# A change to a kernel

A Trainium2 kernel in Tile for eight cores. Each change is traced through the code before it is run; then its result is given, and at the end why.

## The inputs

From the reference program:

~~~python
kernel_name = 'mk_vit_tower_d1_tok_img1024_r4_b50127'
~~~

The reference program's inputs, by name, type and shape, before any split over the cores:

~~~text
x: bfloat16 [64, 3, 96, 96]
L0_tok_W: bfloat16 [256, 768]
L0_tok_b: bfloat16 [256]
L0_tok_class_token: bfloat16 [1, 1, 256]
L0_tok_pos_embedding: bfloat16 [1, 37, 256]
L0_attn_Wq: bfloat16 [256, 256]
L0_attn_bq: bfloat16 [256]
L0_attn_Wk: bfloat16 [256, 256]
L0_attn_bk: bfloat16 [256]
L0_attn_Wv: bfloat16 [256, 256]
L0_attn_bv: bfloat16 [256]
L0_attn_Wo: bfloat16 [256, 256]
L0_attn_bo: bfloat16 [256]
L0_attn_R: bfloat16 [16, 16]
L0_ffn_rms_w: bfloat16 [256]
L0_ffn_gate_w: bfloat16 [8, 256]
L0_ffn_W1: bfloat16 [8, 256, 1024]
L0_ffn_b1: bfloat16 [8, 1024]
L0_ffn_W2: bfloat16 [8, 1024, 256]
L0_ffn_b2: bfloat16 [8, 256]
~~~

## The kernel

This version passes the check below.

~~~python
import numpy as np
import ml_dtypes
import concourse.bass as bass
from concourse import mybir
from concourse.libnrt import ArmIdentity, get_dma_mask_from_physical
F32 = mybir.dt.float32
FR = mybir.dt.float32r
BF = mybir.dt.bfloat16
F16 = mybir.dt.float16
I32 = mybir.dt.int32
ALU = mybir.AluOpType
ACT = mybir.ActivationFunctionType
AX = mybir.AxisListType
ENG = mybir.EngineType
PSUM = bass.MemoryType.PSUM
NB = 8
S = 38
T = NB * S
GR = [(0, 3), (3, 3), (6, 2)]
E = 8
CAP = 296
def input_shard_spec():
    return {"x": (("core_a", "core_b", "hbm"), None, None, None)}
def _consts():
    bf = ml_dtypes.bfloat16
    i = np.arange(128)
    c1 = np.eye(128, dtype=np.float32).astype(bf)
    c = np.zeros((128, 4 * 128), np.float32)
    c[:, 0:128] = (i[:, None] // 16) == (i[None, :] // 16)
    c[:, 128:256] = i[:, None] < i[None, :]
    for t in range(114):
        n = t % S
        if n < 37:
            c[n, 256 + t] = 1
            c[37, 256 + t] = n > 0
            c[38, 256 + t] = n == 0
    c[0:16, 384:512] = np.arange(16)[:, None] == (i[None, :] % 16)
    f = np.zeros((128, 168), np.float32)
    for t in range(114):
        f[t, t // S] = (t % S) < 37
        f[t, 3] = (t % S) < 37
    f[:, 4] = 1e-5
    f[:, 5] = 1e-11
    f[:, 6] = 1e-8
    f[:, 7] = i
    f[:, 8] = i + 128
    f[:, 9] = i + 256
    for g, (_, nb) in enumerate(GR):
        f[:, 10 + g] = np.where((i < nb * S) & (i % S < 37), -1e20, 1e20)
    f[:, 16:144] = np.eye(128)
    f[:, 144:168] = np.arange(24) % 8 != 0
    iota = np.broadcast_to(np.arange(CAP, dtype=np.float16), (128, CAP)).copy()
    return c1, c.astype(bf), f, iota
def kernel(tc, ins, outs):
    nc = tc.nc
    out = outs[0]
    c1_d, c2_d, cf_d, io_d = _consts()
    c1_d = nc.inline_tensor(c1_d, name="c1_c")
    c2_d = nc.inline_tensor(c2_d, name="c2_c")
    cf_d = nc.inline_tensor(cf_d, name="cf_c")
    io_d = nc.inline_tensor(io_d, name="io_c")
    V, A, P, G = nc.vector, nc.scalar, nc.tensor, nc.gpsimd
    SP = nc.sync
    from contextlib import ExitStack
    st = ExitStack()
    with st:
        sb = st.enter_context(tc.tile_pool(name="sb", bufs=1))
        wk = st.enter_context(tc.tile_pool(name="wk", bufs=3))
        x = ins["x"]
        xsb = [sb.tile([72, 16 * 96], BF, name=f"x{g}", tag="x3", bufs=6) for g in range(2)]
        wt_sb = sb.tile([128, 2, 768], BF, name="wt_sb", tag="x3", bufs=6)
        wa = {n: sb.tile([128, 2, 256], BF, name=f"w{n}_sb") for n in "qkvo"}
        idt = sb.tile([128, 128], BF, name="idt")
        c2 = sb.tile([128, 512], BF, name="c2")
        cf = sb.tile([128, 168], F32, name="cf")
        iota = sb.tile([128, CAP], F16, name="iota")
        p39 = sb.tile([128, 256], BF, name="p39")
        b6 = sb.tile([6, 128], BF, name="b6")
        rms8 = sb.tile([8, 256], BF, name="rms8")
        r16 = sb.tile([16, 16], BF, name="r16")
        rows = sb.tile([128, 2, 256], BF, name="rows")
        gw = sb.tile([8, 256], BF, name="gw")
        b2 = sb.tile([128, 256], BF, name="b2")
        ohT = sb.tile([128, T], BF, name="ohT")
        b1 = sb.tile([128, 1024], BF, name="b1")
        w1 = [sb.tile([128, 2, 1024], BF, name=f"w1_{e}") for e in range(E)]
        w2 = [sb.tile([128, 8, 256], BF, name=f"w2_{e}") for e in range(E)]
        wz = sb.tile([128, 256], BF, name="wz")
        for t in (wz, p39, rows, b2):
            V.memset(t[:], 0.0)
        def ldx(g):
            SP.dma_start(out=xsb[g][:], in_=x[4 * g:4 * g + 4].rearrange("b c (gh ph) w -> (b c gh) (ph w)", ph=16))
        def ldw(eng, n):
            eng.dma_start(out=wa[n][:], in_=ins[f"L0_attn_W{n}"][:, :].rearrange("(t p) k -> p t k", p=128))
        A.dma_start(out=idt[:], in_=c1_d[:, :])
        ldx(0)
        ldx(1)
        A.dma_start(out=wt_sb[:], in_=ins["L0_tok_W"][:, :].rearrange("(t p) k -> p t k", p=128))
        A.preload_act_table_set("natural_log_exp_and_others")
        SP.dma_start(out=c2[:], in_=c2_d[:, :])
        ldw(SP, "k")
        SP.dma_start(out=p39[0:37, :], in_=ins["L0_tok_pos_embedding"][0])
        ldw(SP, "q")
        SP.dma_start(out=cf[:], in_=cf_d[:, :])
        ldw(SP, "v")
        ldw(SP, "o")
        G.dma_start(out=p39[37:38, :], in_=ins["L0_tok_b"][:].unsqueeze(0))
        G.dma_start(out=p39[38:39, :], in_=ins["L0_tok_class_token"][0])
        G.dma_start(out=b6[0:2, :], in_=ins["L0_attn_bq"][:].rearrange("(t p) -> t p", p=128))
        G.dma_start(out=b6[2:4, :], in_=ins["L0_attn_bk"][:].rearrange("(t p) -> t p", p=128))
        G.dma_start(out=r16[:], in_=ins["L0_attn_R"][:, :])
        G.dma_start(out=b6[4:6, :], in_=ins["L0_ffn_rms_w"][:].rearrange("(t p) -> t p", p=128))
        pt = sb.tile([128, 2, 3, T], BF, name="pt")
        ptz = pt[:].rearrange("p h c (b s) -> p (h c b) s", s=S)
        V.memset(ptz[:, :, 0:1], 0.0)
        V.memset(ptz[:, :, 37:38], 0.0)
        ones = sb.tile([128, 128], BF, name="ones")
        V.memset(ones[:], 1.0)
        onesf = sb.tile([128, 8], F32, name="onesf")
        V.memset(onesf[:], 1.0)
        G.dma_start(out=rows[0:1, 0, :], in_=ins["L0_attn_bv"][:].unsqueeze(0))
        G.dma_start(out=rows[0:1, 1, :], in_=ins["L0_attn_bo"][:].unsqueeze(0))
        G.dma_start(out=gw[:], in_=ins["L0_ffn_gate_w"][:, :])
        G.dma_start(out=rms8[:], in_=ins["L0_ffn_rms_w"][:].unsqueeze(0).to_broadcast([8, 256]))
        G.dma_start(out=iota[:], in_=io_d[:, :])
        G.dma_start(out=b2[0:8, :], in_=ins["L0_ffn_b2"][:, :])
        G.memset(b1[:], 0.0)
        G.dma_start(out=b1[0:8, :], in_=ins["L0_ffn_b1"][:, :])
        for e in range(E):
            SP.dma_start(out=w1[e][:], in_=ins["L0_ffn_W1"][e].rearrange("(t p) f -> p t f", p=128))
            SP.dma_start(out=w2[e][:], in_=ins["L0_ffn_W2"][e].rearrange("(t p) d -> p t d", p=128))
        idb = idt[:]
        blk = c2[:, 0:128]
        tri = c2[:, 128:256]
        e39 = c2[:, 256:384]
        rep = c2[0:16, 384:512]
        idf = cf[:, 16:144]
        bdn = sb.tile([128, 128], FR, name="bdn")
        bd1 = sb.tile([128, 128], FR, name="bd1")
        idr = sb.tile([128, 128], FR, name="idr")
        xh = sb.tile([128, 3, 256], BF, name="xh")
        G.tensor_scalar(bdn[:], blk, -1.0 / 32.0, None, op0=ALU.mult)
        G.tensor_copy(bd1[:], blk)
        G.memset(xh[96:128, 0:2, :], 0.0)
        G.memset(xh[64:128, 2, :], 0.0)
        G.tensor_copy(idr[:], idf)
        h2 = sb.tile([128, 3, 256], F32, name="h2")
        G.memset(h2[96:128, 0:2, :], 0.0)
        G.memset(h2[64:128, 2, :], 0.0)
        psF = st.enter_context(tc.tile_pool(name="psF", bufs=1, space=PSUM))
        psA_cm = tc.tile_pool(name="psA", bufs=4, space=PSUM)
        psA = psA_cm.__enter__()
        def bank(shape, dt=F32):
            return psA.tile(shape, dt, tag="b", name="bank")
        hp0 = psF.tile([128, 256], F32, tag="f0", name="hp0")
        hp1 = psF.tile([128, 256], F32, tag="f1", name="hp1")
        hp2 = psF.tile([128, 256], F32, tag="f3", name="hp2")
        fill = psF.tile([128, 512], F32, tag="f2", name="fill")
        hps = [hp0[:], hp1[:], hp2[:]]
        def warm(n, n_=256):
            for _ in range(n):
                P.matmul(fill[:, 0:n_], wz[:, 0:128], wz[:, 0:n_], start=True, stop=True)
        warm(13)
        def pad(n, n_=256):
            for _ in range(n):
                tc.keep_in_program_order(P.matmul(fill[:, 256:256 + n_], wz[:, 0:128], wz[:, 0:n_], start=True, stop=True))
        wtT = sb.tile([128, 6, 256], BF, name="wtT", tag="x3", bufs=6)
        def xpose(g):
            xp = sb.tile([72, 6, 16, 16], BF, name=f"xp{g}", tag="x3", bufs=6)
            xv = xsb[g][:].rearrange("p (ph gw pw) -> p gw ph pw", ph=16, gw=6)
            tc.keep_in_program_order(V.tensor_copy(xp[:, 0:3], xv[:, 0:3]))
            tc.keep_in_program_order(V.tensor_copy(xp[:, 3:6], xv[:, 3:6]))
            return xp
        def xturn(g, xp):
            for hh in range(2):
                tp = bank([128, 6, 72], BF)
                for gwi in range(6):
                    P.transpose(tp[:, gwi, :], xp[:, gwi, hh * 8:(hh + 1) * 8, :].rearrange("p a b -> p (a b)"), idb[0:72, 0:72])
                src = tp[:].rearrange("p gw (b c gh) -> p c b gh gw", b=4, c=3)
                dst = pt[:, hh].rearrange("p c (b s) -> p c b s", s=S)[:, :, 4 * g:4 * g + 4, 1:37].rearrange(
                    "p c b (gh gw) -> p c b gh gw", gh=6)
                for c in range(3):
                    if c == 1:
                        tc.keep_in_program_order(V.tensor_copy(dst[:, c], src[:, c]))
                    else:
                        A.copy(dst[:, c], src[:, c])
        def wpose(h):
            tp = bank([128, 3, 256], BF)
            for k in range(3):
                for t in range(2):
                    P.transpose(tp[:, k, t * 128:(t + 1) * 128], wt_sb[:, t, (h * 3 + k) * 128:(h * 3 + k + 1) * 128], idb)
            if h == 0:
                V.tensor_copy(wtT[:, h * 3:h * 3 + 3, :], tp[:])
            else:
                A.copy(wtT[:, h * 3:h * 3 + 3, :], tp[:])
        for g, (b0, nb) in enumerate(GR):
            P.matmul(hps[g][0:nb * S, :], e39[:, 0:nb * S], p39[:], start=True, stop=False)
        xps = [xpose(0), xpose(1)]
        xturn(0, xps[0])
        pad(2)
        xturn(1, xps[1])
        wpose(0)
        wpose(1)
        wT = {}
        def apose(n, eng):
            wT[n] = sb.tile([128, 2, 256], FR, name=f"wT{n}")
            tp = bank([128, 2, 256], BF)
            for k in range(2):
                for t in range(2):
                    P.transpose(tp[:, k, t * 128:(t + 1) * 128], wa[n][:, t, k * 128:(k + 1) * 128], idb)
            if eng is A:
                A.copy(wT[n][:], tp[:])
            else:
                V.tensor_copy(wT[n][:], tp[:])
        apose("k", A)
        apose("q", V)
        apose("v", A)
        apose("o", A)
        mp = bank([128, 6], BF)
        P.transpose(mp[:], b6[:], idb[0:6, 0:6])
        bqk = sb.tile([128, 6], F32, name="bqk")
        A.copy(bqk[:], mp[:])
        rp = bank([128, 128])
        P.matmul(rp[:].rearrange("p (h d) -> p h d", h=8), rep, r16[:].unsqueeze(1).to_broadcast([16, 8, 16]), start=True, stop=True)
        rps = sb.tile([128, 128], F32, name="rps")
        A.activation(rps[:], rp[:], ACT.Copy, scale=0.25)
        bdr = sb.tile([128, 128], FR, name="bdr")
        G.tensor_tensor(bdr[:], rps[:], blk, op=ALU.mult)
        xlT = sb.tile([128, 2, T], FR, name="xlT")
        for g, (b0, nb) in enumerate(GR):
            m, t0 = nb * S, b0 * S
            hp = hps[g]
            for hh in range(2):
                for c in range(3):
                    P.matmul(hp[0:m, :], pt[:, hh, c, t0:t0 + m], wtT[:, c * 2 + hh, :], start=False, stop=(hh == 1 and c == 2))
        pad(8)
        xls, mvs, rss = [], [], []
        def pin(i):
            tc.keep_in_program_order(i)
        def ln_stats(g):
            m = GR[g][1] * S
            s6 = wk.tile([128, 6], F32, name="l16")
            mv = wk.tile([128, 2], F32, name="l1mv")
            rs = wk.tile([128, 1], F32, name="rs")
            pin(V.bn_stats(s6[0:m, :], hps[g][0:m, :]))
            pin(V.bn_aggr(mv[0:m, :], s6[0:m, :]))
            pin(A.activation(rs[0:m], mv[0:m, 1:2], ACT.Ln, bias=cf[0:m, 4:5]))
            pin(A.activation(rs[0:m], rs[0:m], ACT.Exp, scale=-0.5))
            mvs.append(mv)
            rss.append(rs)
        def ln_norm(g):
            m = GR[g][1] * S
            xl = wk.tile([128, 256], F32, name="xl")
            pin(V.tensor_scalar(xl[0:m, :], hps[g][0:m, :], mvs[g][0:m, 0:1], rss[g][0:m, 0:1], op0=ALU.subtract, op1=ALU.mult))
            xls.append(xl)
        ln_stats(0)
        ln_stats(1)
        ln_norm(0)
        ln_stats(2)
        ln_norm(1)
        ln_norm(2)
        gc = sb.tile([8, 256], F32, name="gc")
        gm = sb.tile([8, 1], F32, name="gm")
        pin(G.tensor_tensor(gc[:], gw[:], rms8[:], op=ALU.mult))
        pin(V.tensor_reduce(gm[:], gc[:], axis=AX.X, op=ALU.add))
        pin(G.tensor_scalar(gm[:], gm[:], 1.0 / 256, None, op0=ALU.mult))
        pin(G.tensor_scalar(gc[:], gc[:], gm[:, 0:1], None, op0=ALU.subtract))
        for g, (b0, nb) in enumerate(GR):
            m, t0 = nb * S, b0 * S
            tp = bank([128, 2, 128])
            if g:
                pad(4)
            for k in range(2):
                P.transpose(tp[:, k, 0:m], xls[g][0:m, k * 128:(k + 1) * 128], idf[0:m, 0:m])
            if g == 1:
                V.tensor_copy(xlT[:, :, t0:t0 + m], tp[:, :, 0:m])
            else:
                A.copy(xlT[:, :, t0:t0 + m], tp[:, :, 0:m])
        qk = {}
        def proj(n, bi):
            raw = sb.tile([128, 2, T], FR, name=f"{n}T", tag="q", bufs=4)
            sq = sb.tile([128, 2, T], FR, name=f"{n}sq", tag="q", bufs=4)
            for o in range(2):
                pq = bank([128, T])
                for k in range(2):
                    P.matmul(pq[:], wT[n][:, k, o * 128:(o + 1) * 128], xlT[:, k, :], start=(k == 0), stop=(k == 1))
                A.activation(sq[:, o, :], pq[:], ACT.Square, bias=bqk[:, bi + o:bi + o + 1])
                (pin if n == "k" else id)(V.tensor_scalar(raw[:, o, :], pq[:], bqk[:, bi + o:bi + o + 1], None, op0=ALU.add))
            qk[n] = (raw, sq)
        kp = sb.tile([128, 3, 256], FR, name="kp")
        vs = sb.tile([128, 3, 256], F32, name="vs")
        vx = sb.tile([128, 3, 4, 256], FR, name="vx", tag="v12")
        qp = sb.tile([128, 2, T], FR, name="qp")
        zb = sb.tile([128, 2, T], F32, name="zb")
        pad(2)
        proj("k", 2)
        pad(1)
        for g, (b0, nb) in enumerate(GR):
            m, t0 = nb * S, b0 * S
            vv = bank([128, 256])
            P.matmul(vv[0:m, :], ones[:, 0:m], rows[:, 0, :], start=True, stop=False)
            for k in range(2):
                P.matmul(vv[0:m, :], xlT[:, k, t0:t0 + m], wT["v"][:, k, :], start=False, stop=(k == 1))
            A.copy(vs[0:m, g, :], vv[0:m, :])
            for b in range(nb):
                (G if (g, b) in ((0, 2), (1, 2)) else V).tensor_scalar(vx[0:m, g, b, :], vs[0:m, g, :], cf[0:m, b:b + 1], None, op0=ALU.mult)
        for g, (b0, nb) in enumerate(GR):
            m, t0 = nb * S, b0 * S
            kk = bank([128, 256])
            for o in range(2):
                P.matmul(kk[0:m, o * 128:(o + 1) * 128], qk["k"][0][:, o, t0:t0 + m], bdr[:], start=True, stop=False)
                P.matmul(kk[0:m, o * 128:(o + 1) * 128], qk["k"][1][:, o, t0:t0 + m], bdn[:], start=False, stop=True)
            A.activation(kp[0:m, g, :], kk[0:m, :], ACT.Exp)
        proj("q", 0)
        pad(2)
        for o in range(2):
            pq = bank([128, T])
            P.matmul(pq[:], bdr[:], qk["q"][0][:, o, :], start=True, stop=False)
            P.matmul(pq[:], bdn[:], qk["q"][1][:, o, :], start=False, stop=True)
            A.activation(qp[:, o, :], pq[:], ACT.Exp)
        oT = sb.tile([128, 2, T], FR, name="oT")
        kvb = sb.tile([128, 2, NB, 128], FR, name="kvb", tag="t8", bufs=2)
        pks = {}
        for g, (b0, nb) in enumerate(GR):
            m = nb * S
            for o in range(2):
                pk = bank([128, nb, 128])
                P.matmul(pk[:], kp[0:m, g, o * 128:(o + 1) * 128], vx[0:m, g, 0:nb, o * 128:(o + 1) * 128], start=True, stop=True)
                V.tensor_tensor(kvb[:, o, b0:b0 + nb, :], pk[:], blk.unsqueeze(1).to_broadcast([128, nb, 128]), op=ALU.mult)
            if g == 0:
                for o in range(2):
                    pd = bank([128, T])
                    P.matmul(pd[:], bd1[:], qp[:, o, :], start=True, stop=True)
                    A.activation(zb[:, o, :], pd[:], ACT.Ln, bias=cf[:, 6:7])
                    A.activation(zb[:, o, :], zb[:, o, :], ACT.Exp, scale=-1.0)
            if g == 1:
                gp = bank([128, 2, 8])
                for k in range(2):
                    P.transpose(gp[:, k, :], gc[:, k * 128:(k + 1) * 128], idf[0:8, 0:8])
                bp = bank([128, 8, 8], BF)
                for j in range(8):
                    P.transpose(bp[:, j, :], b1[0:8, j * 128:(j + 1) * 128], idb[0:8, 0:8])
                b1T = sb.tile([128, 8, 8], F32, name="b1T")
                A.copy(b1T[:], bp[:])
                gT = sb.tile([128, 2, 8], F32, name="gT")
                A.copy(gT[:], gp[:])
        for g, (b0, nb) in enumerate(GR):
            tc.keep_in_program_order(P.matmul(hps[g][0:nb * S, :], ones[:, 0:nb * S], rows[:, 1, :], start=False, stop=False, skip_group_check=True))
        pad(4)
        for g, (b0, nb) in enumerate(GR):
            m, t0 = nb * S, b0 * S
            if g:
                pad(3)
            po = bank([128, 2, 128])
            for o in range(2):
                for b in range(nb):
                    P.matmul(po[:, o, b * S:(b + 1) * S], kvb[:, o, b0 + b, :], qp[:, o, (b0 + b) * S:(b0 + b + 1) * S], start=True, stop=True)
            V.tensor_tensor(oT[:, :, t0:t0 + m], po[:, :, 0:m], zb[:, :, t0:t0 + m], op=ALU.mult)
        for g, (b0, nb) in enumerate(GR):
            m, t0 = nb * S, b0 * S
            for o in range(2):
                P.matmul(hps[g][0:m, :], oT[:, o, t0:t0 + m], wT["o"][:, o, :], start=False, stop=(o == 1), skip_group_check=True)
        lg = bank([128, 3, 9])
        mx = sb.tile([128, 3], F32, name="mx")
        eq = sb.tile([128, 3, 8], F32, name="eq")
        ohb = sb.tile([128, 3, 128], BF, name="ohb")
        G.memset(ohb[:], 0.0)
        oh9 = sb.tile([128, 3, 9], BF, name="oh9")
        ohi, ohx = oh9[:, :, 1:9], oh9[:, :, 0:8]
        G.memset(oh9[:], 0.0)
        sc = sb.tile([128, 3], F32, name="sc")
        G.memset(sc[:], 0.0)
        P.matmul(lg[:, :, 8], idf, cf[:, 10:13], start=True, stop=True)
        for g, (b0, nb) in enumerate(GR):
            m = nb * S
            A.copy(h2[0:m, g, :], hps[g][0:m, :])
            tp = bank([128, 2, 128])
            for k in range(2):
                P.transpose(tp[:, k, :], h2[:, g, k * 128:(k + 1) * 128], idf)
            xT = wk.tile([128, 2, 128], F32, name="xT")
            if g == 0:
                V.tensor_copy(xT[:], tp[:])
            else:
                A.copy(xT[:], tp[:])
            for k in range(2):
                P.matmul(lg[:, g, 0:8], xT[:, k, :], gT[:, k, :], start=(k == 0), stop=(k == 1))
        for g, (b0, nb) in enumerate(GR):
            m = nb * S
            s6 = wk.tile([128, 6], F32, name="l26")
            mv = wk.tile([128, 2], F32, name="l2mv")
            V.bn_stats(s6[0:m, :], hps[g][0:m, :])
            V.bn_aggr(mv[0:m, :], s6[0:m, :])
            A.activation(sc[0:m, g:g + 1], mv[0:m, 1:2], ACT.Ln, bias=cf[0:m, 5:6], scale=1.0 + 1e-6)
            A.activation(sc[0:m, g:g + 1], sc[0:m, g:g + 1], ACT.Exp, scale=-0.5)
            if g == 0:
                mv0 = mv
            else:
                nms = wk.tile([128, 1], F32, name="nms")
                G.tensor_scalar(nms[0:m], mv[0:m, 0:1], sc[0:m, g:g + 1], -1.0, op0=ALU.mult, op1=ALU.mult)
                A.activation(xh[0:m, g, :], hps[g][0:m, :], ACT.Identity, scale=sc[0:m, g:g + 1], bias=nms[0:m, 0:1])
        tc.keep_in_program_order(G.tensor_scalar(xh[0:114, 0, :], h2[0:114, 0, :], mv0[0:114, 0:1], sc[0:114, 0:1], op0=ALU.subtract, op1=ALU.mult))
        every = sb.tile([128, 3, 8, 256], BF, name="every", tag="v12")
        tc.keep_in_program_order(G.memset(every[:], 0.0))
        pad(12)
        tc.keep_in_program_order(V.tensor_reduce(mx[:], lg[:], axis=AX.X, op=ALU.max))
        V.tensor_tensor(eq[:], lg[:, :, 0:8], mx[:].unsqueeze(2).to_broadcast([128, 3, 8]), op=ALU.is_ge)
        for g in range(3):
            V.tensor_tensor_scan(oh9[:, g, 1:9], onesf[:], eq[:, g, :], 0.0, op0=ALU.mult, op1=ALU.max)
        V.tensor_tensor(ohb[:, :, 0:8], ohi, ohx, op=ALU.subtract)
        cnt = bank([128, 8])
        for g in range(3):
            P.matmul(cnt[:], ones[:], ohb[:, g, 0:8], start=(g == 0), stop=(g == 2))
        cum = bank([128, 4, 8])
        for g in range(3):
            for g2 in range(3):
                P.matmul(cum[:, g, :], ones[:], ohi[:, g2, :] if g2 < g else ohx[:, g2, :], start=(g2 == 0), stop=False)
            P.matmul(cum[:, g, :], tri, ohb[:, g, 0:8], start=False, stop=True)
        for g2 in range(3):
            P.matmul(cum[:, 3, :], ones[:], ohx[:, g2, :], start=(g2 == 0), stop=(g2 == 2))
        pad(6)
        regs = sb.tile([128, 16], I32, name="regs")
        V.tensor_scalar(regs[:, 0:8], cnt[:], 1.0, None, op0=ALU.max)
        _, cnts = nc.values_load_multi_w_load_instructions(regs[0:1, 0:8], engines=[ENG.PE, ENG.Activation, ENG.DVE], min_val=1, max_val=CAP,
                                                           skip_runtime_bounds_check_because="counts of at most CAP tokens, clamped to 1 from below")
        shP = [P.shape_register(e) for e in range(E)]
        shB = [P.shape_register(E + e) for e in range(E)]
        shA = [A.shape_register(e) for e in range(E)]
        for e in range(0, E, 2):
            P.move_shape([shP[e], shB[e], shP[e + 1], shB[e + 1]], [[(1, cnts[e])], [(0, cnts[e])], [(1, cnts[e + 1])], [(0, cnts[e + 1])]])
        for e in range(0, E, 4):
            A.move_shape(shA[e:e + 4], [[(1, cnts[i]), (512, 2)] for i in range(e, e + 4)])
        lt = sb.tile([128, 3, 8], F32, name="lt")
        slot = sb.tile([128, 3], F32, name="slot")
        V.tensor_tensor(lt[:], cum[:, 0:3, :], ohb[:, :, 0:8], op=ALU.mult)
        V.tensor_reduce(slot[:], lt[:], axis=AX.X, op=ALU.add)
        sl = sb.tile([128, 3, CAP], BF, name="sl")
        for g in range(3):
            V.tensor_scalar(sl[:, g, :], iota[:], slot[:, g:g + 1], cf[:, 3:4], op0=ALU.is_equal, op1=ALU.mult)
        slr = sb.tile([128, 3], FR, name="slr")
        tc.keep_in_program_order(V.tensor_copy(slr[:], slot[:]))
        V.tensor_copy(regs[:, 8:16], cum[:, 3, :])
        _, stv = nc.values_load_multi_w_load_instructions(regs[0:1, 8:16], engines=[ENG.DVE, ENG.Activation], min_val=0, max_val=CAP,
                                                          skip_runtime_bounds_check_because="prefix sums of counts that add up to CAP")
        ld = sb.tile([128, 3, 9], F32, name="ld")
        ex = sb.tile([128, 3, 9], F32, name="ex")
        V.tensor_tensor(ld[:], lg[:], mx[:].unsqueeze(2).to_broadcast([128, 3, 9]), op=ALU.subtract)
        for g in range(3):
            A.activation(ex[:, g, :], ld[:, g, :], ACT.Exp, scale=sc[:, g:g + 1])
        tc.keep_in_program_order(A.preload_act_table_set("silu_and_others"))
        den = sb.tile([128, 3], F32, name="den")
        score = sb.tile([128, 3], F32, name="score")
        V.tensor_reduce(den[:], ex[:], axis=AX.X, op=ALU.add)
        V.reciprocal(score[:], den[:])
        pid = nc.partition_id()
        N = S - 1
        h2p = sb.tile([128, 3, 256], F32, name="h2p")
        scp = sb.tile([128, 3], F32, name="scp")
        for bl in range(3):
            n = 3 if bl < 2 else 2
            nc.sync.dma_start(out=h2p[bl * N:(bl + 1) * N, 0:n, :], in_=h2[bl * S:bl * S + N, 0:n, :])
            nc.sync.dma_start(out=scp[bl * N:(bl + 1) * N, 0:n], in_=score[bl * S:bl * S + N, 0:n])
        def packed(ap):
            return ap.rearrange("p (b s) -> p b s", s=S)[:, :, 0:N]
        xst = sb.tile([128, 2, 2 * CAP], BF, name="xst")
        G.memset(xst[:, :, CAP:], 0.0)
        pxs = [psF.tile([128, 512], F32, tag="f3" if k else "f0", name=f"px{k}") for k in range(2)]
        for g in range(3):
            for k in range(2):
                P.matmul(pxs[k][:, 0:CAP], xh[:, g, k * 128:(k + 1) * 128], sl[:, g, :], start=(g == 0), stop=(g == 2), skip_group_check=True)
        for k in range(2):
            if k == 0:
                A.activation(xst[:, k, 0:CAP], pxs[k][:, 0:CAP], ACT.Copy, scale=bqk[:, 4:5])
            else:
                V.tensor_scalar(xst[:, k, 0:CAP], pxs[k][:, 0:CAP], bqk[:, 5:6], None, op0=ALU.mult)
        slT = sb.tile([128, 3, NB * N], BF, name="slT")
        slb = sb.tile([128, NB * N], F16, name="slb")
        tps = psF.tile([128, T], F32, tag="f2", name="tps")
        tpo = psF.tile([128, T], BF, tag="f1", name="tpo")
        psA_cm.__exit__(None, None, None)
        psB_cm = tc.tile_pool(name="psB", bufs=1, space=PSUM, reuse_waits="tile")
        psB = psB_cm.__enter__()
        hpt = [psB.tile([128, 2, 512], F32, name=f"hp{i}") for i in range(2)]
        yp = [pxs[1], pxs[0]]
        ys = sb.tile([128, 2, CAP * 2], BF, name="ys")
        V.memset(ys[:, :, CAP:384], 0.0)
        xs = [xst] + [sb.tile([128, 2, CAP], BF, name=f"xs{e}", tag="x3" if e < 7 else "q", bufs=6 if e < 7 else 4) for e in range(1, E)]
        hs = [sb.tile([128, 8, 512], BF, name=f"hs{i}", tag="t8", bufs=2) for i in range(2)]
        def mm(*args, **kw):
            tc.keep_in_program_order(P.matmul(*args, **kw))
        def up(e, jj):
            hp = hpt[jj % 2]
            for j2 in range(2):
                j = jj * 2 + j2
                o = hp[:, j2, 0:CAP].shape_from_register(shP[e])
                mm(o, b1[:, j * 128:(j + 1) * 128], idt[:, e:e + 1].to_broadcast([128, CAP]).shape_from_register(shB[e]), start=True, stop=False)
                for k in range(2):
                    mm(o, w1[e][:, k, j * 128:(j + 1) * 128], xs[e][:, k, 0:CAP].shape_from_register(shP[e]), start=False, stop=(k == 1))
            A.activation(hs[e % 2][:, jj * 2:jj * 2 + 2, :].shape_from_register(shA[e]), hp[:].shape_from_register(shA[e]), ACT.Silu)
        def down(e, d):
            for j in range(8):
                mm(yp[d][:, 0:CAP].shape_from_register(shP[e]), w2[e][:, j, d * 128:(d + 1) * 128],
                   hs[e % 2][:, j, 0:CAP].shape_from_register(shP[e]), start=(j == 0), stop=(j == 7))
            yo = ys[:, d, bass.ds(stv[e], CAP) if e else slice(0, CAP)]
            if d == 0 or e < 7:
                tc.keep_in_program_order(V.tensor_copy(yo, yp[d][:, 0:CAP]))
            else:
                A.copy(yo, yp[d][:, 0:CAP])
        def pick(e):
            if e < E:
                tc.keep_in_program_order(V.tensor_copy(xs[e][:], xst[:, :, bass.ds(stv[e], CAP)]))
        pick(1)
        up(0, 0)
        up(0, 1)
        for g, (b0, nb) in enumerate(GR):
            m, t0 = nb * S, b0 * S
            tc.keep_in_program_order(P.transpose(tpo[:, t0:t0 + m], ohb[0:m, g, :], idb[0:m, 0:m]))
            tc.keep_in_program_order(P.matmul(tps[:, t0:t0 + m], slr[0:m, g:g + 1].to_broadcast([m, 128]), idr[0:m, 0:m], start=True, stop=True))
        up(0, 2)
        up(0, 3)
        tc.keep_in_program_order(V.tensor_copy(slb[:].rearrange("p (b s) -> p b s", s=N), packed(tps[:])))
        tc.keep_in_program_order(V.tensor_copy(ohT[:, 0:NB * N].rearrange("p (b s) -> p b s", s=N), packed(tpo[:])))
        pick(2)
        pys = [psF.tile([128, 256], F32, tag="f2", name="py0"), psF.tile([128, 256], F32, tag="f1", name="py1")]
        def bias2(g):
            b0, nb = GR[g]
            mm(pys[g][0:nb * N, :], ohT[:, b0 * N:(b0 + nb) * N], b2[:], start=True, stop=False, skip_group_check=True)
        for e in range(E):
            pick(e + 3)
            if 2 <= e < 5:
                tc.keep_in_program_order(V.tensor_scalar(slT[:, e - 2, :], slb[:], cf[:, 5 + e:6 + e], None, op0=ALU.is_equal))
            if e + 1 < E:
                up(e + 1, 0)
                up(e + 1, 1)
                down(e, 0)
                up(e + 1, 2)
                up(e + 1, 3)
                down(e, 1)
                if e == 1:
                    bias2(0)
                    bias2(1)
            else:
                down(e, 0)
                down(e, 1)
        psB_cm.__exit__(None, None, None)
        psC = st.enter_context(tc.tile_pool(name="psC", bufs=1, space=PSUM, reuse_waits="tile"))
        KT = [(0, 128), (128, 128), (256, 128)]
        yt = sb.tile([128, 3, 256], BF, name="yt")
        res = sb.tile([128, 3, 256], BF, name="res")
        G.memset(res[:], 0.0)
        tpd = [psC.tile([128, 3, 128], BF, name=f"tpd{d}") for d in range(3)]
        pys.append(psC.tile([128, 256], F32, name="py2"))
        for d in range(2):
            for i, (k0, kn) in enumerate(KT):
                tc.keep_in_program_order(P.transpose(tpd[d if i else 2 * d][:, i, :], ys[:, d, k0:k0 + kn], idb))
            if d == 1:
                bias2(2)
            if d == 0:
                pin(V.tensor_copy(yt[:, :, 0:128], tpd[d][:]))
            else:
                pin(A.copy(yt[:, 0, 128:256], tpd[2][:, 0, :]))
                pin(V.tensor_copy(yt[:, 1:3, 128:256], tpd[d][:, 1:3, :]))
        for g, d in ((0, 0), (0, 1), (1, 0), (1, 1), (2, 0), (2, 1)):
            b0, nb = GR[g]
            m = nb * N
            for i in range(3):
                mm(pys[g][0:m, d * 128:(d + 1) * 128], slT[:, i, b0 * N:(b0 + nb) * N], yt[:, i, d * 128:(d + 1) * 128],
                   start=False, stop=(i == 2), skip_group_check=True)
            if d:
                pin(V.scalar_tensor_tensor(res[0:m, g, :], pys[g][0:m, :], scp[0:m, g:g + 1], h2p[0:m, g, :], op0=ALU.mult, op1=ALU.add))
        HALF = [(1, 4), (4, 8)]
        with tc.collective(replica_groups=[list(range(8))], shared_outs=[every[:]], sems=6) as cc:
            by_logical = {ArmIdentity(k, n=128).logical: ArmIdentity(k, n=128).pa for k in range(128)}
            for arm in tc.SwitchCoreId([ENG.Pool], n=128):
                r = arm.logical % 8
                base = arm.logical - r
                pas = [by_logical[base + i] for i in range(8)]
                if r:
                    for g in range(3):
                        cc.remote_dma(every[:, g, r, :], res[:, g, :], remote_sem=cc.sems[g + 3 * (r >= 4)], pid=pas[0].pnc, routing_id=pas[0].rid,
                                      dma_engine_mask=get_dma_mask_from_physical(arm.pa.phys, pas[0].phys))
                else:
                    cc.wait_entry_barrier(synchronizes=[every[:]])
                    for g in range(3):
                        for h, (r0, r1) in enumerate(HALF):
                            total = sum(bin(get_dma_mask_from_physical(p.phys, pas[0].phys)).count("1") for p in pas[r0:r1])
                            cc.wait_inc(cc.sems[g + 3 * h], total, acquire=[every[:, g, r0:r1, :]])
        ov = out[:, :, :].rearrange("(r b) n d -> r (b n) d", r=8)
        with tc.If(pid == 0):
            for g, (b0, nb) in enumerate(GR):
                (nc.scalar if g == 1 else nc.sync).dma_start(out=ov[0, b0 * N:(b0 + nb) * N, :], in_=res[0:nb * N, g, :])
            for g, (b0, nb) in enumerate(GR):
                for h, (r0, r1) in enumerate(HALF):
                    (nc.scalar if h else nc.sync).dma_start(out=ov[r0:r1, b0 * N:(b0 + nb) * N, :].rearrange("r p d -> p r d"), in_=every[0:nb * N, g, r0:r1, :])
~~~

## The check

Each version is built for the chip and then run in the instruction-level simulator with its race detector on. The run must end, and the outputs must be finite and agree with the reference within bounds. A version can fail by a data race, a semaphore race, a deadlock, NaN or inf, wrong values, a read of memory that it has not written, or a refusal by the build. The simulator fills memory that was never written with NaN and refuses most reads of bytes that still belong to an earlier tile. Tile gives a tile its slot at its first write; tiles of one tag take their slots in the order in which the code first writes them, while other ready work may be reordered; a deadlock over slots is found when the kernel is built.

## Change 1, to the kernel above

~~~diff
--- before.py
+++ after.py
@@ -497,18 +497,21 @@
                     mm(o, w1[e][:, k, j * 128:(j + 1) * 128], xs[e][:, k, 0:CAP].shape_from_register(shP[e]), start=False, stop=(k == 1))
             A.activation(hs[e % 2][:, jj * 2:jj * 2 + 2, :].shape_from_register(shA[e]), hp[:].shape_from_register(shA[e]), ACT.Silu)
         def down(e, d):
+            acc = hpt[0][:, 0, :] if (e, d) == (7, 1) else yp[d]
             for j in range(8):
-                mm(yp[d][:, 0:CAP].shape_from_register(shP[e]), w2[e][:, j, d * 128:(d + 1) * 128],
+                mm(acc[:, 0:CAP].shape_from_register(shP[e]), w2[e][:, j, d * 128:(d + 1) * 128],
                    hs[e % 2][:, j, 0:CAP].shape_from_register(shP[e]), start=(j == 0), stop=(j == 7))
             yo = ys[:, d, bass.ds(stv[e], CAP) if e else slice(0, CAP)]
-            if d == 0 or e < 7:
-                tc.keep_in_program_order(V.tensor_copy(yo, yp[d][:, 0:CAP]))
-            else:
-                A.copy(yo, yp[d][:, 0:CAP])
+            if d == 1 or e < 7:
+                tc.keep_in_program_order(V.tensor_copy(yo, acc[:, 0:CAP]))
+            else:
+                pin(A.copy(yo, acc[:, 0:CAP]))
         def pick(e):
             if e < E:
                 tc.keep_in_program_order(V.tensor_copy(xs[e][:], xst[:, :, bass.ds(stv[e], CAP)]))
         pick(1)
+        for c0 in (0, 256):
+            mm(hpt[0][:, 0, c0:c0 + 256], wz[:, 0:128], wz[:, 0:256], start=True, stop=True)
         up(0, 0)
         up(0, 1)
         for g, (b0, nb) in enumerate(GR):
~~~

### Trace

1. Hunk lines in order.
   - `acc = hpt[0][:, 0, :] if (e, d) == (7, 1) else yp[d]`: the last accumulation moves from `pxs[0]` (tag f0) to the first bank of `hpt[0]` in psB.
   - `mm(acc[:, 0:CAP]...` and the two copies read through `acc`.
   - `if d == 1 or e < 7`: at e = 7, d = 1 is evacuated on VectorE, and d = 0 by `pin(A.copy(...))`.
   - Before `up(0, 0)`: two matmuls of `wz` into `hpt[0][:, 0, 0:256]` and `[256:512]`.

2. Operand legality. `hpt[0]` is `[128, 2, 512]` F32, 4096 bytes per partition, so index 0 of the middle dim is exactly one 2 KiB bank. `acc[:, 0:CAP]` slices an AP again, as `ohx[:, g2, :]` does with `ohx`. The result has the same form as `hp[:, j2, 0:CAP]`, to which `shP[e]` is already applied in `up`. 296 columns stay inside the bank. The new matmuls have a 128x128 stationary and a 256-column moving operand, both from `wz`, zeroed by `V.memset` at the start. Legal.

3. Does the copy of (7, 1) read columns nobody wrote? The matmul writes only cnts[7] columns, say 30, while `acc[:, 0:CAP]` reads 296. `up` also writes only cnts[e] columns, so columns 30..295 of a fresh `hpt[0]` could be unwritten for every expert. The added loop writes c0 = 0 (columns 0..255) and c0 = 256 (columns 256..511) of the tile itself. The second `start=True` clears the bank's written bits but, as the Trainium skill's PSUM page states, not the data. So all 296 columns hold zero, or a finite `up` value over it. No NaN, and the bytes are `hpt[0]`'s own.

4. Do the stale columns reach the output? They land in `ys[:, 1, stv[7]+cnts[7]:]`. The prefix sums end at 296 = CAP, so the stale part starts at column 296. The write ends at most at 296 + 296 = 592, the width of `ys`. The last `KT` transpose reads 256..383, so rows 40..127 of that `yt` slice are stale. `slT[:, 2, :]` compares slots with i + 256, and slots stop at 295; those rows are 0. Earlier `up` results are finite pre-activations, and zero times finite is zero. The contribution vanishes.

5. Does the new write overtake a reader of `hpt[0]`? Trip e = 6: `up(7, 2)` has jj % 2 = 0 and fills `hpt[0]`, read by its Silu; `up(7, 3)` uses `hpt[1]`. Then `down(6, 1)`, `down(7, 0)`, `down(7, 1)`. Tile records write-after-read on the tile and makes the matmul wait for that Silu. `down(7, 1)` also consumes `hs[1][:, j]` for j to 7, which comes from the still later Silu of `up(7, 3)`. The bank has no concurrent accessor.

6. Swapped evacuators. For d = 0, ScalarE writes `ys[:, 0, ds(stv[7], CAP)]` after seven VectorE writes that overlap it. Tile sees the same range and orders the write across engines. `stv` is loaded for `ENG.DVE` and `ENG.Activation`, so the offset register exists on ScalarE. For d = 1, all eight writes are on VectorE. The d = 0 source `yp[0]` is `pxs[1]`, fully initialised by the 0:CAP gather. The dispatch order pinned by `pin` agrees with the dataflow.

7. Slots: can the earlier first write of `hpt[0]` or its longer life form a cycle? At the start, the `wz` matmul needs the psA banks under `hpt[0]` released, as `up(0, 0)` did; their readers stand earlier in the code. PE orders `wz`, then `up(0, 0)`, on the same bank. At the end psC takes psB's four banks: three `tpd` and `py2`. Whichever tile covers `hpt[0]` now waits for the VectorE copy of (7, 1). That copy waits on matmuls that precede the transposes on PE, and on nothing from psC. The wait goes one way; some overlap is lost.

8. Semaphores, collective and pool shapes are untouched; no space is added.

9. Weighing. The riskiest access is the 296-column read of `hpt[0]` after a matmul of cnts[7] columns. It is closed by `for c0 in (0, 256): mm(hpt[0][:, 0, c0:c0 + 256], ...)`, with stale values masked by `slT`. The bank handover to psC is closed by tile release. The forecast is a pass, with slight doubt over the scheduler's treatment of the new pin.

Verdict before the run: it passes the check (chance of passing: 87 in 100).

### Result

The version passed the check.

## Why change 1 passed

A near version read memory that it had not written, or went out of bounds:

~~~text
concourse.bass_interp.WorkerFailure: Worker process crashed during simulation: 1 (exit code 1), 2 (exit code 1), 3 (exit code 1), 4 (exit code 1), 5 (exit code 1), 6 (exit code 1), 7 (exit code 1), 8 (exit code 1)
Worker 1 raised RuntimeError: Attempt to read data for psum tensor hp0_806 (id: 55) accessed memory that's potentially conflicting with
- bank_506 (line 154, id: 35)
- bank_535 (line 154, id: 41)
~~~

From that version to this one:

~~~diff
--- before.py
+++ after.py
@@ -511,4 +511,6 @@
                 tc.keep_in_program_order(V.tensor_copy(xs[e][:], xst[:, :, bass.ds(stv[e], CAP)]))
         pick(1)
+        for c0 in (0, 256):
+            mm(hpt[0][:, 0, c0:c0 + 256], wz[:, 0:128], wz[:, 0:256], start=True, stop=True)
         up(0, 0)
         up(0, 1)
~~~

The weak place is the copy `V.tensor_copy(yo, acc[:, 0:CAP])` for (7, 1). It reads 296 columns, but `down` writes `acc` under `shP[e]`, so only cnts[7] columns. The old source, `yp[1]` = `pxs[0]`, was safe because the gather matmul wrote `pxs[k][:, 0:CAP]` in full. In `hpt[0]`, `up` also writes only cnts[e] columns, and psB takes over PSUM that psA's `bank` tiles held.

The added loop writes columns 0..255 and 256..511 of `hpt[0][:, 0, :]` from the zeroed `wz` before `up(0, 0)`. Every column read then belongs to `hpt[0]` and is finite. The later `start=True` matmuls clear written bits, not data (the Trainium skill's PSUM page).

The near version lacks only that loop. Its message says a read of `hp0_806` met bytes of `bank_506` and `bank_535`. It does not name the reading instruction, but only the Silu and this copy read `hpt[0]`, and the Silu reads through `shA[e]`, so only the cnts[e] columns that `up` has just written; that leaves this copy. The deciding rule is the check's own: the simulator refuses most reads of bytes that still belong to an earlier tile, this copy's among them.

Zeros or old `up` values past the count do no harm: for d = 1 they start at `ys` column 296 (297 if the last count was clamped to 1), and `slT[:, 2, :]` is 0 for slots above 295.

On a chip. No chip run of this version is shown, and a pass in the simulator leaves that open.

The trace in hindsight. The forecast was right. Step 3 decided it: it set the 296-column read against the cnts[7] columns written and named the loop that fills the rest, which is the near version's fault. Step 4 supplied the second half, that the extra columns meet zeros in `slT`.

The pass settles, for the simulator, the doubts in steps 6 and 7: the ScalarE copy into `ys[:, 0, ...]` after seven VectorE writes, and the reuse of psB's four banks by `tpd` and `py2`, raised no race and no deadlock. Step 7's lost overlap was not run as a timing. The count of 30 in step 3 is an example; the real counts are not printed.

To carry over. When an accumulation written through a shape register moves to another PSUM tile but is evacuated at full width, check that some earlier write under that same tile covers every column read, and that the surplus columns are masked later.
